# A change to a kernel

A Trainium2 kernel in Tile. Each change is traced through the code before it is run; then its result is given, and at the end why.

## The reference

~~~python
import numpy as np
import jax
import jax.numpy as jnp
def _softmax(x, axis=-1):
    return jax.nn.softmax(x, axis=axis)
def _gelu(x):
    return jax.nn.gelu(x, approximate=True)
def _silu(x):
    return jax.nn.silu(x)
def _sigmoid(x):
    return jax.nn.sigmoid(x)
def _layernorm(x, axis=-1, eps=1e-05):
    m = jnp.mean(x, axis=axis, keepdims=True)
    v = jnp.var(x, axis=axis, keepdims=True)
    return (x - m) / jnp.sqrt(v + eps)
def _scatter_add(tgt, idx, src, axis=0):
    return tgt.at[idx].add(src)
def _segment_sum(src, seg, n):
    return jax.ops.segment_sum(src, seg, n)
kernel_name = 'mk_seq_preln_d1_jaxref_r4_f66671'
def setup_inputs(seed: int=0):
    np.random.seed(seed)
    _w = jnp.asarray
    def _L0_attn_setup():
        import jax, jax.numpy as jnp
        import numpy as np
        import math
        N_HEAD = 16
        N_EMBD = 256
        HEAD_D = N_EMBD // N_HEAD
        BASE = 2500
        def rope(Y):
            d = Y.shape[-1]
            t = Y.shape[-2]
            theta = BASE ** (-2.0 * jnp.arange(d // 2, dtype=Y.dtype) / d)
            theta2 = jnp.concatenate([theta, theta], axis=0)
            pos = jnp.arange(1, t + 1, dtype=Y.dtype)
            C = pos[:, None] * theta2[None, :]
            cos, sin = (jnp.cos(C), jnp.sin(C))
            Y2 = jnp.concatenate([-Y[..., d // 2:], Y[..., :d // 2]], axis=-1)
            return Y * cos + Y2 * sin
        key = jax.random.key(seed)
        ks = jax.random.split(key, 9)
        s = 0.02
        x = jax.random.normal(ks[0], (4, 512, N_EMBD), dtype=jnp.float32)
        Wq = jax.random.normal(ks[1], (N_EMBD, N_EMBD), dtype=jnp.float32) * s
        bq = jnp.zeros((N_EMBD,), dtype=jnp.float32)
        Wk = jax.random.normal(ks[2], (N_EMBD, N_EMBD), dtype=jnp.float32) * s
        bk = jnp.zeros((N_EMBD,), dtype=jnp.float32)
        Wv = jax.random.normal(ks[3], (N_EMBD, N_EMBD), dtype=jnp.float32) * s
        bv = jnp.zeros((N_EMBD,), dtype=jnp.float32)
        Wo = jax.random.normal(ks[4], (N_EMBD, N_EMBD), dtype=jnp.float32) * s
        bo = jnp.zeros((N_EMBD,), dtype=jnp.float32)
        return {'x': x, 'Wq': Wq, 'bq': bq, 'Wk': Wk, 'bk': bk, 'Wv': Wv, 'bv': bv, 'Wo': Wo, 'bo': bo}
    _L0_attn_in = _L0_attn_setup()
    def _L0_ffn_setup():
        import jax, jax.numpy as jnp
        import numpy as np
        BLOCK = 16
        _GRID = jnp.array([0.0, 0.5, 1.0, 1.5, 2.0, 3.0, 4.0, 6.0], dtype=jnp.float32)
        _MID = jnp.array([0.25, 0.75, 1.25, 1.75, 2.5, 3.5, 5.0], dtype=jnp.float32)
        def fp4_quant_dequant(x):
            shape = x.shape
            xb = x.reshape(shape[:-1] + (shape[-1] // BLOCK, BLOCK))
            scale = jnp.max(jnp.abs(xb), axis=-1, keepdims=True) / 6.0
            scale = jnp.maximum(scale, jnp.float32(1e-12))
            xn = xb / scale
            idx = jnp.searchsorted(_MID, jnp.abs(xn))
            q = _GRID[idx] * jnp.sign(xn) * scale
            return q.reshape(shape)
        def fp4_linear(x, w):
            xq = fp4_quant_dequant(x)
            wq = fp4_quant_dequant(w)
            return jnp.einsum('bsk,nk->bsn', xq, wq)
        key = jax.random.key(seed)
        k1, k2, k3, k4 = jax.random.split(key, 4)
        H, I = (256, 704)
        x = jax.random.normal(k1, (4, 1024, H), dtype=jnp.float32)
        w_gate = jax.random.normal(k2, (I, H), dtype=jnp.float32) * 0.02
        w_up = jax.random.normal(k3, (I, H), dtype=jnp.float32) * 0.02
        w_down = jax.random.normal(k4, (H, I), dtype=jnp.float32) * 0.02
        return {'x': x, 'w_gate': w_gate, 'w_up': w_up, 'w_down': w_down}
    _L0_ffn_in = _L0_ffn_setup()
    _d = {'L0_attn_x': _L0_attn_in['x'], 'L0_attn_Wq': _L0_attn_in['Wq'], 'L0_attn_bq': _L0_attn_in['bq'], 'L0_attn_Wk': _L0_attn_in['Wk'], 'L0_attn_bk': _L0_attn_in['bk'], 'L0_attn_Wv': _L0_attn_in['Wv'], 'L0_attn_bv': _L0_attn_in['bv'], 'L0_attn_Wo': _L0_attn_in['Wo'], 'L0_attn_bo': _L0_attn_in['bo'], 'L0_ffn_w_gate': _L0_ffn_in['w_gate'], 'L0_ffn_w_up': _L0_ffn_in['w_up'], 'L0_ffn_w_down': _L0_ffn_in['w_down']}
    _x0 = _d['L0_attn_x']
    _d['L0_attn_x'] = jax.random.normal(jax.random.fold_in(jax.random.key(seed), 1), (2, 2048, 256), dtype=_x0.dtype)
    del _x0
    return _d
def reference(L0_attn_x, L0_attn_Wq, L0_attn_bq, L0_attn_Wk, L0_attn_bk, L0_attn_Wv, L0_attn_bv, L0_attn_Wo, L0_attn_bo, L0_ffn_w_gate, L0_ffn_w_up, L0_ffn_w_down):
    def _L0_attn_ref(x, Wq, bq, Wk, bk, Wv, bv, Wo, bo):
        import jax, jax.numpy as jnp
        import numpy as np
        import math
        N_HEAD = 16
        N_EMBD = 256
        HEAD_D = N_EMBD // N_HEAD
        BASE = 2500
        def rope(Y):
            d = Y.shape[-1]
            t = Y.shape[-2]
            theta = BASE ** (-2.0 * jnp.arange(d // 2, dtype=Y.dtype) / d)
            theta2 = jnp.concatenate([theta, theta], axis=0)
            pos = jnp.arange(1, t + 1, dtype=Y.dtype)
            C = pos[:, None] * theta2[None, :]
            cos, sin = (jnp.cos(C), jnp.sin(C))
            Y2 = jnp.concatenate([-Y[..., d // 2:], Y[..., :d // 2]], axis=-1)
            return Y * cos + Y2 * sin
        b, t, _ = x.shape
        def split_heads(y):
            return y.reshape(b, t, N_HEAD, HEAD_D).transpose(0, 2, 1, 3)
        q = split_heads(x @ Wq.T + bq)
        k = split_heads(x @ Wk.T + bk)
        v = split_heads(x @ Wv.T + bv)
        q, k = (rope(q), rope(k))
        scale = math.sqrt(HEAD_D)
        att = jnp.einsum('bhqd,bhkd->bhqk', q, k) / scale
        mask = jnp.tril(jnp.ones((t, t), dtype=bool))
        att = jnp.where(mask, att, -jnp.inf)
        att = jax.nn.softmax(att, axis=-1)
        y = jnp.einsum('bhqk,bhkd->bhqd', att, v)
        y = y.transpose(0, 2, 1, 3).reshape(b, t, N_EMBD)
        return y @ Wo.T + bo
    def _L0_ffn_ref(x, w_gate, w_up, w_down):
        import jax, jax.numpy as jnp
        import numpy as np
        BLOCK = 16
        _GRID = jnp.array([0.0, 0.5, 1.0, 1.5, 2.0, 3.0, 4.0, 6.0], dtype=jnp.float32)
        _MID = jnp.array([0.25, 0.75, 1.25, 1.75, 2.5, 3.5, 5.0], dtype=jnp.float32)
        def fp4_quant_dequant(x):
            shape = x.shape
            xb = x.reshape(shape[:-1] + (shape[-1] // BLOCK, BLOCK))
            scale = jnp.max(jnp.abs(xb), axis=-1, keepdims=True) / 6.0
            scale = jnp.maximum(scale, jnp.float32(1e-12))
            xn = xb / scale
            idx = jnp.searchsorted(_MID, jnp.abs(xn))
            q = _GRID[idx] * jnp.sign(xn) * scale
            return q.reshape(shape)
        def fp4_linear(x, w):
            xq = fp4_quant_dequant(x)
            wq = fp4_quant_dequant(w)
            return jnp.einsum('bsk,nk->bsn', xq, wq)
        gate = fp4_linear(x, w_gate)
        y = fp4_linear(x, w_up)
        h = jax.nn.silu(gate) * y
        return fp4_linear(h, w_down)
    x = L0_attn_x
    x = x + _L0_attn_ref(_layernorm(x, axis=-1), L0_attn_Wq, L0_attn_bq, L0_attn_Wk, L0_attn_bk, L0_attn_Wv, L0_attn_bv, L0_attn_Wo, L0_attn_bo)
    x = x + _L0_ffn_ref(_layernorm(x, axis=-1), L0_ffn_w_gate, L0_ffn_w_up, L0_ffn_w_down)
    return x
_drawn_inputs = setup_inputs
def setup_inputs(seed=0):
    import zlib
    import numpy as np
    out = dict(_drawn_inputs(seed))
    spreads = {'L0_attn_bq': (0.0, 0.8),
     'L0_attn_bk': (0.0, 0.8),
     'L0_attn_bv': (0.0, 0.3),
     'L0_attn_bo': (0.0, 0.1)}
    factors = {'L0_attn_Wq': 8.0, 'L0_attn_Wk': 8.0, 'L0_attn_Wv': 8.0}
    for name, (base, spread) in spreads.items():
        noise = np.random.default_rng([zlib.crc32(name.encode()), seed]).standard_normal(out[name].shape)
        drawn = base * np.exp(spread * noise) if base else spread * noise
        out[name] = jnp.asarray(drawn.astype(out[name].dtype))
    for name, factor in factors.items():
        out[name] = (out[name] * factor).astype(out[name].dtype)
    return out
~~~

## The kernel

This version passes the check below. Parts that the changes do not touch are left out, as marked.

~~~python
from contextlib import ExitStack
import concourse.bass as bass
import concourse.tile as tile
from concourse import mybir
from concourse._compat import with_exitstack
from concourse.masks import make_identity
F32 = mybir.dt.float32
F32R = mybir.dt.float32r
BF16 = mybir.dt.bfloat16
I32 = mybir.dt.int32
AF = mybir.ActivationFunctionType
ALU = mybir.AluOpType
AX = mybir.AxisListType
PSUM = bass.MemoryType.PSUM
P = 128
N_HEAD = 16
HD = 16
SLOT = 32
STRIP = 64
GROUP = 4
NG = N_HEAD // GROUP
NDUO = N_HEAD // 2
AUG = HD + 1
ROPE_BASE = 2500
LN_EPS = 1e-5
NEG = -1.0e30
CH = 512
TPC = CH // P
BLOCK = 16
ORDERED = (
# ... lines 31 to 35 left out
MAGIC = 1.5 * 2.0**22
EXPONENT = 0x7F800000
NUDGE = 1.0 - 1.5 * 2.0**-23
def merged(*lists):
    lists = [x for x in lists if x]
    done = [0] * len(lists)
    out = []
    while any(d < len(x) for d, x in zip(done, lists)):
        i = min(
            (i for i in range(len(lists)) if done[i] < len(lists[i])),
            key=lambda i: (done[i] + 0.5) / len(lists[i]),
        )
        out.append(lists[i][done[i]])
        done[i] += 1
    return out
# ... lines 51 to 68 left out
):
    nc = tc.nc
    B, T, E = x.shape
    I = w_gate.shape[0]
    NT = T // P
    NC = T // CH
    KE = E // P
    KI = -(-I // P)
    IH = I // 2
    NBLK = E // P
    DUOS = NDUO // NBLK
    HEADS = N_HEAD // NBLK
    const = ctx.enter_context(tc.tile_pool(name="const", bufs=1))
    qry = ctx.enter_context(tc.tile_pool(name="qry", bufs=5))
    spill = ctx.enter_context(
        tc.tile_pool(name="spill", bufs=4, space=bass.MemoryType.DRAM)
    )
    att = ctx.enter_context(tc.tile_pool(name="att", bufs=2))
    exps = ctx.enter_context(tc.tile_pool(name="exps", bufs=4))
    pre = ctx.enter_context(tc.tile_pool(name="pre", bufs=1))
    ffn = ctx.enter_context(tc.tile_pool(name="ffn", bufs=2))
    ps_s = ctx.enter_context(tc.tile_pool(name="ps_s", bufs=3, space=PSUM))
    ps_a = ctx.enter_context(tc.tile_pool(name="ps_a", bufs=1, space=PSUM))
    ps_m = ctx.enter_context(tc.tile_pool(name="ps_m", bufs=1, space=PSUM))
    ident = const.tile([P, P], F32, name="ident")
    make_identity(nc, ident)
    def triangle(name, sign):
        full = pre.tile([P, 2, P], F32, tag="xnT", name="tri")
        nc.gpsimd.memset(full, 0.0)
        for strip in range(2):
            part = full[strip * STRIP : (strip + 1) * STRIP]
            nc.gpsimd.affine_select(
                out=part,
                in_=part,
                compare_op=ALU.is_ge,
                fill=NEG,
                base=0,
                pattern=[[-sign * STRIP, 2], [sign, P]],
                channel_multiplier=-sign,
            )
        t = const.tile([P, 2, P], BF16, name=name)
        nc.vector.tensor_copy(t, full)
        return t
    mask_q = triangle("mask_q", 1)
    mask_k = triangle("mask_k", -1)
    pick = const.tile([P, STRIP], BF16, name="pick")
    for strip in range(2):
        rows = slice(strip * STRIP, (strip + 1) * STRIP)
        nc.vector.tensor_copy(pick[rows], ident[rows, rows])
    less = []
    for d in range(2):
        flat = pre.tile([P, P], F32, tag="cs", name="flat")
        nc.gpsimd.memset(flat, 0.0)
        for h in range(2):
            r = STRIP * h + SLOT * d
            nc.gpsimd.memset(flat[r : r + SLOT], -1.0)
        t = const.tile([P, P], F32R, name=f"less{d}")
        nc.vector.tensor_copy(t, flat)
        less.append(t)
    minus_half = const.tile([P, 1], F32, name="minus_half")
    nc.gpsimd.memset(minus_half, -0.5)
    mslots = const.tile([P, TPC, GROUP, SLOT], F32, name="mslots")
    nc.gpsimd.memset(mslots, 0.0)
    bqk = const.tile([P, 2, 2, NBLK], F32, name="bqk")
    brows = pre.tile([4 * NBLK, P], F32, tag="xn", name="brows", bufs=3)
    for i, vec in enumerate((bq, bk)):
        plain = vec.rearrange("(n o) -> n o", n=NBLK)
        nc.scalar.dma_start(brows[i * NBLK : (i + 1) * NBLK], plain)
        rows = brows[(2 + i) * NBLK : (3 + i) * NBLK]
        for s in range(2):
            nc.scalar.dma_start(
                rows.rearrange("n (h s e) -> n h s e", s=2, e=HD // 2)[:, :, s],
                plain.rearrange("n (h s e) -> n h s e", s=2, e=HD // 2)[:, :, 1 - s],
            )
    bvb = const.tile([P, E], F32, name="bvb")
    bob = const.tile([P, E], F32, name="bob")
# ... lines 145 to 147 left out
    for c in range(NC):
        for blk in range(NBLK):
            kTs[c, blk] = const.tile([P, DUOS, CH], F32R, name=f"kT{c}_{blk}")
            v = const.tile([P, TPC * HEADS * AUG + HD], F32, name=f"v{c}_{blk}")
            vs[c, blk] = v
    wqkT = const.tile([P, KE, 2, 2, E], F32, name="wqkT")
    wvT = const.tile([P, KE, E], F32, name="wvT")
    woT = const.tile([P, KE, E], F32, name="woT")
    wgT = const.tile([P, KE, I], F32, name="wgT")
    wuT = const.tile([P, KE, I], F32, name="wuT")
    wdT = const.tile([P, KI, E], F32, name="wdT")
    def small(cols, name):
        return ps_m.tile([P, CH], F32, tag="pm", name=name)[:, :cols]
    last = {}
    seen = 0
    def in_order():
# ... lines 164 to 166 left out
        for ins in reversed(made):
            if len(new) == len(made) - seen:
                break
            new.append(ins)
        for ins in reversed(new):
            if ins.engine not in ORDERED:
                continue
            if ins.engine in last:
                tc.add_manual_dep(
                    ins,
                    last[ins.engine],
                    mybir.DependencyInfo(
                        mybir.DependencyClass.NoSync, mybir.DependencyReason.DATA
                    ),
                    reason="order of tracing",
                )
            last[ins.engine] = ins.name
        seen = len(made)
    def deviation(pool, src):
        stats = pool.tile([P, 6], F32, tag="stats", name="stats")
        mv = pool.tile([P, 2], F32, tag="mv", name="mv")
        ve = pool.tile([P, 1], F32, tag="ve", name="ve")
        rstd = pool.tile([P, 1], F32, tag="rstd", name="rstd")
        nc.vector.bn_stats(stats, src)
        nc.vector.bn_aggr(mv, stats)
        nc.gpsimd.tensor_scalar(ve, mv[:, 1:2], LN_EPS, 1.0, ALU.add, ALU.mult)
        nc.gpsimd.tensor_tensor(rstd, ve, minus_half, ALU.pow)
        return mv, rstd
    def normed(dst, src, mv, rstd):
        nc.vector.tensor_scalar(dst, src, mv[:, 0:1], rstd, ALU.subtract, ALU.mult)
    def fp4(src, engine=nc.gpsimd, step_of=None):
        r, n = src.shape
        nb = n // BLOCK
        def blocks(t):
            return t.rearrange("p (n k) -> p n k", k=BLOCK)
        def spread(t):
            return t.unsqueeze(2).to_broadcast([r, nb, BLOCK])
        scale = ffn.tile([P, nb], F32, tag=f"scale{n}", name="scale")[:r]
        def scaled():
            inv = ffn.tile([P, nb], F32, tag=f"inv{n}", name="inv")[:r]
            nc.vector.tensor_reduce(
                scale, blocks(src), AX.X, ALU.max, apply_absolute_value=True
            )
            nc.vector.tensor_scalar(scale, scale, 1.0 / 6.0, 1e-12, ALU.mult, ALU.max)
            nc.vector.reciprocal(inv, scale)
            nc.gpsimd.tensor_scalar(inv, inv, NUDGE, 1.0, ALU.mult, ALU.mult)
            engine.tensor_tensor(blocks(src), blocks(src), spread(inv), ALU.mult)
        def rounded():
            if step_of:
                step = step_of("step")[:r, :n]
            else:
                step = ffn.tile([P, I], F32, tag="step", name="step", bufs=1)[:r, :n]
            nc.vector.tensor_scalar(
                step.bitcast(I32), src.bitcast(I32), EXPONENT, None, ALU.bitwise_and
            )
            nc.vector.tensor_scalar(step, step, 1.0, MAGIC, ALU.max, ALU.mult)
            engine.tensor_tensor(src, src, step, ALU.add)
            engine.tensor_tensor(src, src, step, ALU.subtract)
            engine.tensor_tensor(blocks(src), blocks(src), spread(scale), ALU.mult)
        return scaled, rounded
    def load_plain(w, tag, pool=pre):
        raw = pool.tile([P, KE, E], F32, tag=tag, name="wraw")
        nc.sync.dma_start(raw, w.rearrange("(r p) i -> p r i", p=P))
        return raw
    def transpose_plain(raw, put):
        pt = small(KE * E, "ptw").rearrange("p (k r o) -> p k r o", k=KE, r=KE)
        for k in range(KE):
            for r in range(KE):
                nc.tensor.transpose(pt[:, k, r, :], raw[:, r, k * P : (k + 1) * P], ident)
        put(pt.rearrange("p k r o -> p k (r o)"))
    def put_exchanged(i):
        def put(pt):
            nc.scalar.copy(wqkT[:, :, i, 0, :], pt)
            for k in range(KE):
                dst = wqkT[:, k, i, 1, :].rearrange("p (h s e) -> p h s e", s=2, e=HD // 2)
                src = pt[:, k].rearrange("p (h s e) -> p h s e", s=2, e=HD // 2)
                for s in range(2):
                    nc.scalar.copy(dst[:, :, s], src[:, :, 1 - s])
        return put
    def load_rounded(w, row, rows, col, cols, put):
        st = {}
        def load():
            raw = ffn.tile([P, E], F32, tag="xn", name="wr", bufs=2)[:rows, :cols]
            nc.sync.dma_start(raw, w[row : row + rows, col : col + cols])
            st["raw"] = raw
            st["scaled"], st["rounded"] = fp4(raw)
        def turn():
            pt = small(KE * P, "ptr").rearrange("p (k o) -> p k o", k=KE)
            for k in range(0, cols, P):
                n = min(P, cols - k)
                nc.tensor.transpose(
                    pt[:n, k // P, :rows], st["raw"][:, k : k + n], ident[:rows, :rows]
                )
            put(pt)
        return [
            (0, load),
            (3, lambda: st["scaled"]()),
            (2, lambda: st["rounded"]()),
            (4, turn),
        ]
    def weight_items():
        items = []
        for w, wT in ((w_gate, wgT), (w_up, wuT)):
            for row in range(0, I, P):
                rows = min(P, I - row)
                def put(pt, wT=wT, row=row, rows=rows):
                    nc.scalar.copy(wT[:, :, row : row + rows], pt[:, :, :rows])
                items.append(load_rounded(w, row, rows, 0, E, put))
        for row in range(0, E, P):
            for col in range(0, I, E):
                cols = min(E, I - col)
                def put(pt, row=row, col=col, cols=cols):
                    for k in range(0, cols, P):
                        n = min(P, cols - k)
                        nc.scalar.copy(
                            wdT[:n, (col + k) // P, row : row + P], pt[:n, k // P, :]
                        )
                items.append(load_rounded(w_down, row, P, col, cols, put))
        return items
    xnTs, qTs = {}, {}
    def norm_steps(b, c):
        st = {}
        def load(i):
            t = c * TPC + i
            if i == 0:
                xnTs[b, c] = pre.tile([P, KE, CH], F32, tag="xnT", name="xnT")
            st[i] = pre.tile([P, E], F32, tag="xn", name="xin", bufs=3)
            nc.sync.dma_start(st[i], x[b, t * P : (t + 1) * P, :])
        def spread(i):
            st[i] = st[i], *deviation(pre, st[i])
        def norm(i):
            st[i], *by = st[i]
            normed(st[i], st[i], *by)
        def turn(i):
            pt = small(KE * P, "ptx").rearrange("p (k o) -> p k o", k=KE)
            for k in range(KE):
                nc.tensor.transpose(pt[:, k, :], st[i][:, k * P : (k + 1) * P], ident)
            nc.scalar.copy(xnTs[b, c][:, :, i * P : (i + 1) * P], pt)
# ... lines 305 to 310 left out
    def project_steps(b, c, blk):
        cols = slice(blk * P, (blk + 1) * P)
        st = {}
        def begin():
            if b == 0:
                nc.gpsimd.memset(vs[c, blk], 1.0)
            st["cs"] = pre.tile([P, 2, CH], F32, tag="cs", name="cs")
            nc.sync.dma_start(
                st["cs"].rearrange("p s q -> p (s q)"),
                rope[:, c * 2 * CH : (c + 1) * 2 * CH],
            )
        def product(i):
            xnT = xnTs[b, c]
            pj = ps_s.tile([P, 2, CH], F32, tag="ps", name="pj")
            t1 = pre.tile([P, CH], F32, tag="t1", name="t1")
            t2 = pre.tile([P, CH], F32R, tag="t2", name="t2")
# ... lines 327 to 346 left out
        def laid_out(i):
            t1, t2 = st["turned"]
            high = pre.tile([P, CH], F32R, tag="high", name="high")
            nc.scalar.copy(high, t1)
            nc.gpsimd.tensor_tensor(t2, t1, high.bitcast(F32), ALU.subtract)
            parts = spill.tile([DUOS, 2, 2, HD, CH], F32, tag="parts", name="parts")
# ... lines 353 to 357 left out
            if i == 0:
                for half in range(2):
                    qTs[b, c, 2 * blk + half] = qry.tile(
# ... lines 361 to 380 left out
        def values():
            pv = small(CH, "pv").rearrange("p (i o) -> p i o", i=TPC)
            for i in range(TPC):
                for k in range(KE):
                    nc.tensor.matmul(
                        pv[:, i, :],
                        lhsT=xnTs[b, c][:, k, i * P : (i + 1) * P],
                        rhs=wvT[:, k, cols],
                        start=(k == 0),
                        stop=(k == KE - 1),
                    )
            nc.vector.tensor_tensor(
                vs[c, blk][:, : TPC * HEADS * AUG].rearrange(
                    "p (i h e) -> p i h e", i=TPC, e=AUG
                )[:, :, :, 1:],
                pv.rearrange("p i (h e) -> p i h e", e=HD),
                bvb[:, cols]
                .rearrange("p (h e) -> p h e", e=HD)
                .unsqueeze(1)
                .to_broadcast([P, TPC, HEADS, HD]),
                ALU.add,
            )
        return [
            (0, begin),
            (4, lambda: product(0)),
            (5, lambda: laid_out(0)),
            (4, lambda: product(1)),
            (5, lambda: laid_out(1)),
            (1, values),
        ]
    def strips(t, h, *rest):
        return t[(slice(STRIP * h, STRIP * (h + 1)), *rest)]
    def masked(sc, h, col, mask):
        for half in range(2):
            at = STRIP * half
            nc.tensor.matmul(
                sc[:, h, col + at : col + at + STRIP],
                lhsT=strips(mask, h, half),
                rhs=strips(pick, h),
                start=False,
                stop=(half == 1),
            )
    maxima = {}
    def max_steps(b, c, g):
        steps = []
        st = {}
        def one(i, kc, d):
            qT = qTs[b, c, g]
            kT = kTs[kc, g // 2]
            if "mx" not in st:
                st["mx"] = att.tile([P, TPC, 2, 2], F32, tag="mx", name="mx")
            if (kc, d) == (0, 0) and c:
                st["parts"] = att.tile([P, 2, 2, NC], F32, tag="parts", name="parts", bufs=3)
            duo = 2 * (g % 2) + d
            cols = CH if kc < c else (i + 1) * P
            sc = ps_s.tile([P, 2, CH], F32, tag="ps", name="sc")
            for h in range(2):
                nc.tensor.matmul(
                    sc[:, h, :cols],
                    lhsT=strips(qT, h, d, slice(i * P, (i + 1) * P)),
                    rhs=strips(kT, h, duo, slice(0, cols)),
                    start=True,
                    stop=(kc < c),
                )
            if kc == c:
                for h in range(2):
                    masked(sc, h, cols - P, mask_q)
            dst = st["mx"][:, i, :, d : d + 1] if c == 0 else st["parts"][:, :, d, kc : kc + 1]
            nc.vector.tensor_reduce(dst, sc[:, :, :cols], AX.X, ALU.max)
            if c and (kc, d) == (c, 1):
                nc.vector.tensor_reduce(
                    st["mx"][:, i].rearrange("p h d -> p (h d)"),
                    st["parts"][:, :, :, : c + 1].rearrange("p h d k -> p (h d) k"),
                    AX.X,
                    ALU.max,
                )
        def split():
            mx = st["mx"].rearrange("p i h d -> p i (h d)")
            nc.vector.tensor_copy(mslots[:, :, :, 0].bitcast(F32R), mx)
            nc.vector.tensor_tensor(mslots[:, :, :, 1], mx, mslots[:, :, :, 0], ALU.subtract)
        def turn():
            pt = small(CH, "ptm").rearrange("p (i q) -> p i q", i=TPC)
            for i in range(TPC):
                nc.tensor.transpose(
                    pt[:, i, :], mslots[:, i].rearrange("p s d -> p (s d)"), ident
                )
            mT = att.tile([P, CH], F32R, tag="mT", name="mT")
            nc.scalar.copy(mT, pt.rearrange("p i q -> p (i q)"))
            maxima[b, c, g] = mT
        for i in range(TPC):
            for kc in range(c + 1):
                for d in range(2):
                    steps.append(lambda i=i, kc=kc, d=d: one(i, kc, d))
        return steps, split, turn
    rows = {}
    def value_steps(b, c, g):
        nk = TPC * (c + 1)
        st = {}
        def offset(j):
            return max(0, j - TPC * c) * P
        def score(j, d):
            qT = qTs[b, c, g]
            kT = kTs[j // TPC, g // 2]
            mT = maxima[b, c, g]
            off = offset(j)
            duo = 2 * (g % 2) + d
            sc = ps_s.tile([P, 2, CH], F32, tag="ps", name="sx")
            ex = exps.tile([P, 2, CH], F32, tag="ex", name="ex")
            st[j, d] = ex
            jj = (j % TPC) * P
            for h in range(2):
                nc.tensor.matmul(
                    sc[:, h, off:],
                    lhsT=strips(kT, h, duo, slice(jj, jj + P)),
                    rhs=strips(qT, h, d, slice(off, CH)),
                    start=True,
                    stop=False,
                )
            for h in range(2):
                nc.tensor.matmul(
                    sc[:, h, off:],
                    lhsT=strips(less[d], h),
                    rhs=strips(mT, h, slice(off, CH)),
                    start=False,
                    stop=(j < TPC * c),
                )
            if j >= TPC * c:
                for h in range(2):
                    masked(sc, h, off, mask_k)
            nc.scalar.activation(ex[:, :, off:], sc[:, :, off:], AF.Exp, scale=HD**-0.5)
        def weigh(j):
            if j == 0:
                st["av"] = ps_a.tile([P, CH], F32, tag="av", name="av")
            v = vs[j // TPC, g // 2]
            off = offset(j)
            for d in range(2):
                for h in range(2):
                    s = 2 * d + h
                    at = ((j % TPC) * HEADS + GROUP * (g % 2) + s) * AUG
                    nc.tensor.matmul(
                        st["av"][SLOT * s : SLOT * (s + 1), off:],
                        lhsT=v[:, at : at + SLOT],
                        rhs=st[j, d][:, h, off:],
                        start=(j == 0),
                        stop=(j == nk - 1),
                    )
        def close():
            st["avs"] = att.tile([P, CH], F32, tag="avs", name="avs", bufs=1)
            nc.scalar.copy(st["avs"], st["av"])
        def divide():
            pt = small(CH, "pty").rearrange("p (i s d) -> p i s d", i=TPC, s=GROUP)
            for i in range(TPC):
                nc.tensor.transpose(
                    pt[:, i].rearrange("p s d -> p (s d)"),
                    st["avs"][:, i * P : (i + 1) * P],
                    ident,
                )
            den = att.tile([P, TPC, GROUP, 1], F32, tag="den", name="den")
            nc.vector.reciprocal(den, pt[:, :, :, 0:1])
            if g == 0:
                rows[b, c] = att.tile([P, TPC, E], F32, tag="y", name="y")
# ... lines 542 to 558 left out
        return steps, divide
    def transposed(src, dst):
        n = src.shape[1]
        for k0 in range(0, n, CH):
            pt = small(CH, "pth").rearrange("p (k o) -> p k o", o=P)
            full = min(TPC, (n - k0) // P)
            rest = min(CH, n - k0) - full * P
            for k in range(full + (rest > 0)):
                m = P if k < full else rest
                at = k0 + k * P
                nc.tensor.transpose(pt[:m, k, :], src[:, at : at + m], ident)
            k1 = k0 // P
            nc.scalar.copy(dst[:, k1 : k1 + full, :], pt[:, :full, :])
            if rest:
                nc.scalar.copy(dst[:rest, k1 + full, :], pt[:rest, full, :])
    def ffn_steps(b, c, i, last=False):
        st = {}
        t = c * TPC + i
        own = None
        def token(slot, tag, bufs):
            nonlocal own
            if not last:
                return ffn.tile([P, E], F32, tag=tag, name=tag, bufs=bufs)
            if own is None:
                own = qry.tile([P, TPC, E], F32, tag="qT", name="own")
            return own[:, slot, :]
        def wide(tag):
            if not last:
                return ffn.tile([P, KI * P], F32, tag=tag, name=tag, bufs=1)
            return exps.tile([P, 2 * CH], F32, tag="ex", name=tag)[:, : KI * P]
        def load():
            st["x0"] = token(0, "x0", 1)
            nc.sync.dma_start(st["x0"], x[b, t * P : (t + 1) * P, :])
        def turn_attended():
            nc.gpsimd.tensor_tensor(st["x0"], st["x0"], bob, ALU.add)
            st["yT"] = token(1, "xT", 2).rearrange("p (k o) -> p k o", k=KE)
            transposed(rows[b, c][:, i, :], st["yT"])
        def attended():
            po = small(E, "po")
            for k in range(KE):
                nc.tensor.matmul(
                    po,
                    lhsT=st["yT"][:, k, :],
# ... lines 602 to 605 left out
            st["x1"] = token(2, "x1", 2)
            nc.vector.tensor_tensor(st["x1"], po, st["x0"], ALU.add)
            st["by"] = deviation(ffn, st["x1"])
        def scaled():
            st["xn"] = token(3, "xn", 2)
            normed(st["xn"], st["x1"], *st["by"])
            first, st["rounded"] = fp4(
                st["xn"], step_of=(lambda _: token(0, "x0", 1)) if last else None
            )
            first()
        def turn_normed():
            st["xrT"] = token(1, "xT", 2).rearrange("p (k o) -> p k o", k=KE)
            transposed(st["xn"], st["xrT"])
        def gated(wT, what):
            pg = ps_s.tile([P, 2, CH], F32, tag="ps", name="pg")
            for half in range(2):
                for k in range(KE):
                    nc.tensor.matmul(
                        pg[:, half, :IH],
                        lhsT=st["xrT"][:, k, :],
                        rhs=wT[:, k, half * IH : (half + 1) * IH],
                        start=(k == 0),
                        stop=(k == KE - 1),
                    )
            if what == "gate":
                st["h"] = wide("h")[:, :I].rearrange("p (a n) -> p a n", a=2)
                nc.scalar.activation(st["h"], pg[:, :, :IH], AF.Tanh, scale=0.5)
                nc.vector.scalar_tensor_tensor(
                    st["h"], st["h"], 1.0, pg[:, :, :IH], ALU.add, ALU.mult
                )
            else:
                nc.vector.scalar_tensor_tensor(
                    st["h"], pg[:, :, :IH], 0.5, st["h"], ALU.mult, ALU.mult
                )
        def scaled_gated():
            st["hf"] = st["h"].rearrange("p a n -> p (a n)")
            first, st["rounded"] = fp4(
                st["hf"], nc.vector if last else nc.gpsimd, wide if last else None
            )
            first()
        def turn_gated():
            st["hrT"] = wide("hrT").rearrange("p (k o) -> p k o", k=KI)
            transposed(st["hf"][:, :CH], st["hrT"])
        def turn_rest():
            transposed(st["hf"][:, CH:], st["hrT"][:, TPC:, :])
        def down():
            po = small(E, "pd")
            for k in range(KI):
                n = min(P, I - k * P)
                nc.tensor.matmul(
                    po,
                    lhsT=st["hrT"][:n, k, :],
# ... lines 658 to 660 left out
                )
            nc.vector.tensor_tensor(st["x1"], po, st["x1"], ALU.add)
            nc.sync.dma_start(out[b, t * P : (t + 1) * P, :], st["x1"])
        return [
            (0, load),
            (3, turn_attended),
            (1.5, attended),
            (3, scaled),
            (2, lambda: st["rounded"]()),
            (4, turn_normed),
            (1.5, lambda: gated(wgT, "gate")),
            (2, lambda: gated(wuT, "up")),
            (2, scaled_gated),
            (3, lambda: st["rounded"]()),
            (6, turn_gated),
            (1, turn_rest),
            (1.5, down),
        ]
    order = [(b, c) for b in range(B) for c in range(NC)]
    slots = NG * len(order)
    def run(steps):
        for step in steps:
            step()
            in_order()
    def placed(steps, lo, hi):
        lags = [lag for lag, _ in steps]
        lags[0] = 0
        at, out = 0, []
        for lag, step in zip(lags, (step for _, step in steps)):
            at += lag
            out.append((lo + (hi - lo) * at / max(sum(lags), 1), step))
        return out
    place = [0]
    for n in range(slots + 1):
        cost = 0.4 * (order[n // NG][1] + 1) if n < slots else 0
        if n:
            cost += 0.6 * (order[(n - 1) // NG][1] + 1)
        place.append(place[-1] + cost)
    main = []
    left, before, behind, divides = [], [], [], []
    for n in range(slots + 1):
        now, end = [], []
        if n < slots:
            now, split, turn = max_steps(*order[n // NG], n % NG)
            end = [split]
        lead = merged(now[:4], behind)
# ... lines 707 to 723 left out
        at, use = place[2 * m - 2], place[2 * m]
# ... lines 725 to 748 left out
    at = 0
    for k in range(len(order) - 1):
        lo = max(at, ready[k])
        last_k = NC - 1 if k < NC - 1 else len(order) - 1
        until = ready[last_k] if k < NC - 1 else end
        at = lo + (until - lo) / (last_k - k)
        if NG * k + 10 < slots:
            at = min(at, lo + (place[NG * k + 10] - lo) / 0.85)
        share = (at - lo) / TPC
        for i in range(TPC):
            side += placed(
                ffn_steps(*order[k], i), lo + i * share, lo + (i + 1.25) * share
            )
    rest = [step for _, step in norm_steps(*order[0])]
    run([rest[0]])
    raw_q = load_plain(wq, "t1")
    run(rest[1:3])
    steps = [step for _, step in project_steps(*order[0], 0)]
    raw_k = load_plain(wk, "high")
    run([steps[0]])
    raw_v = load_plain(wv, "t2")
    transpose_plain(raw_q, put_exchanged(0))
    pt = small(4 * NBLK, "ptb")
    nc.tensor.transpose(pt, brows, ident[: 4 * NBLK, : 4 * NBLK])
    nc.scalar.copy(bqk.rearrange("p a b c -> p (a b c)"), pt)
    run(rest[3:])
    transpose_plain(raw_k, put_exchanged(1))
    run([steps[1]])
    transpose_plain(raw_v, lambda pt: nc.scalar.copy(wvT, pt))
    run(steps[2:])
    run(step for _, step in sorted(main + side, key=lambda at: at[0]))
    tail = []
    at = [0, 0, 1.5, 5.5, 8, 11, 12, 14.5, 17.3, 20, 26.7, 27.2, 28.2]
    for i in range(TPC):
        for n, (_, step) in enumerate(ffn_steps(*order[-1], i, True)):
            tail.append((at[n] + i * (3.5 if n < 6 else 9.5), step))
    run(step for _, step in sorted(tail, key=lambda at: at[0]))
def rope_table(t):
    import numpy as np
    half = HD // 2
    theta = np.float32(ROPE_BASE) ** (
        np.float32(-2.0) * np.arange(half, dtype=np.float32) / np.float32(HD)
    )
    theta = np.concatenate([theta, theta]).astype(np.float32)
    angle = np.arange(1, t + 1, dtype=np.float32)[:, None] * theta[None, :]
    sign = np.where(np.arange(HD) < half, -1.0, 1.0).astype(np.float32)
    both = np.stack([np.cos(angle), np.sin(angle) * sign], axis=1).astype(np.float32)
    both = both.reshape(t // CH, CH, 2, HD).transpose(3, 0, 2, 1).reshape(HD, -1)
    return np.ascontiguousarray(np.tile(both, (P // HD, 1)))
_INS = [
# ... lines 799 to 811 left out
def kernel(**inputs):
# ... lines 813 to 822 left out
    for name, a in given.items():
        arrays[f"in_{name}_dram"] = a
        args.append(
            nc.dram_tensor(
# ... lines 827 to 829 left out
    args.append(
        nc.dram_tensor("out_0_dram", shape, _mybir.dt.float32, kind="ExternalOutput").ap()
# ... lines 832 to 837 left out
~~~

## The check

Each version is built for the chip and then run in the instruction-level simulator with its race detector on. The run must end, and the outputs must be finite and agree with the reference within bounds. A version can fail by a data race, a semaphore race, a deadlock, NaN or inf, wrong values, a read of memory that it has not written, or a refusal by the build. The simulator fills memory that was never written with NaN and refuses most reads of bytes that still belong to an earlier tile. Tile gives a tile its slot at its first write; tiles of one tag take their slots in the order in which the code first writes them, while other ready work may be reordered; a deadlock over slots is found when the kernel is built. The race detector takes semaphore waits and drains, with what follows from them, as order. Queue order serves between TensorE's matmuls and transposes, except in the row-tile case below; on another engine it does not order a compute instruction's write after an earlier compute instruction's read, whatever the distance. It also counts as data races, when nothing orders them, two engines on one PSUM bank and 32-partition quadrant, reads included; two matmuls from different row tiles of one tiling mode into one bank and quadrant; and two Pool instructions in which different Q7 cores both read or both write the same 16 partitions, the cores being counted from each operand's start partition. A wait on an engine's compute instruction covers its earlier compute instructions. Most reads of SBUF or PSUM bytes last written under another tensor's name are refused, padding included.

## Change 1, to the kernel above

~~~diff
--- before.py
+++ after.py
@@ -92,29 +92,17 @@
     ps_m = ctx.enter_context(tc.tile_pool(name="ps_m", bufs=1, space=PSUM))
     ident = const.tile([P, P], F32, name="ident")
     make_identity(nc, ident)
-    def triangle(name, sign):
-        full = pre.tile([P, 2, P], F32, tag="xnT", name="tri")
-        nc.gpsimd.memset(full, 0.0)
-        for strip in range(2):
-            part = full[strip * STRIP : (strip + 1) * STRIP]
-            nc.gpsimd.affine_select(
-                out=part,
-                in_=part,
-                compare_op=ALU.is_ge,
-                fill=NEG,
-                base=0,
-                pattern=[[-sign * STRIP, 2], [sign, P]],
-                channel_multiplier=-sign,
-            )
-        t = const.tile([P, 2, P], BF16, name=name)
-        nc.vector.tensor_copy(t, full)
-        return t
-    mask_q = triangle("mask_q", 1)
-    mask_k = triangle("mask_k", -1)
-    pick = const.tile([P, STRIP], BF16, name="pick")
-    for strip in range(2):
-        rows = slice(strip * STRIP, (strip + 1) * STRIP)
-        nc.vector.tensor_copy(pick[rows], ident[rows, rows])
+    ahead = const.tile([P, P], F32, name="ahead")
+    nc.gpsimd.memset(ahead, 0.0)
+    nc.gpsimd.affine_select(
+        out=ahead,
+        in_=ahead,
+        compare_op=ALU.is_ge,
+        fill=NEG,
+        base=0,
+        pattern=[[-1, P]],
+        channel_multiplier=1,
+    )
     less = []
     for d in range(2):
         flat = pre.tile([P, P], F32, tag="cs", name="flat")
@@ -197,6 +185,7 @@
     def fp4(src, engine=nc.gpsimd, step_of=None):
         r, n = src.shape
         nb = n // BLOCK
+        st = {}
         def blocks(t):
             return t.rearrange("p (n k) -> p n k", k=BLOCK)
         def spread(t):
@@ -211,19 +200,22 @@
             nc.vector.reciprocal(inv, scale)
             nc.gpsimd.tensor_scalar(inv, inv, NUDGE, 1.0, ALU.mult, ALU.mult)
             engine.tensor_tensor(blocks(src), blocks(src), spread(inv), ALU.mult)
-        def rounded():
+        def moved():
             if step_of:
                 step = step_of("step")[:r, :n]
             else:
                 step = ffn.tile([P, I], F32, tag="step", name="step", bufs=1)[:r, :n]
+            st["step"] = step
             nc.vector.tensor_scalar(
                 step.bitcast(I32), src.bitcast(I32), EXPONENT, None, ALU.bitwise_and
             )
             nc.vector.tensor_scalar(step, step, 1.0, MAGIC, ALU.max, ALU.mult)
             engine.tensor_tensor(src, src, step, ALU.add)
-            engine.tensor_tensor(src, src, step, ALU.subtract)
+        def back():
+            engine.tensor_tensor(src, src, st["step"], ALU.subtract)
+        def unscaled():
             engine.tensor_tensor(blocks(src), blocks(src), spread(scale), ALU.mult)
-        return scaled, rounded
+        return scaled, moved, back, unscaled
     def load_plain(w, tag, pool=pre):
         raw = pool.tile([P, KE, E], F32, tag=tag, name="wraw")
         nc.sync.dma_start(raw, w.rearrange("(r p) i -> p r i", p=P))
@@ -249,7 +241,7 @@
             raw = ffn.tile([P, E], F32, tag="xn", name="wr", bufs=2)[:rows, :cols]
             nc.sync.dma_start(raw, w[row : row + rows, col : col + cols])
             st["raw"] = raw
-            st["scaled"], st["rounded"] = fp4(raw)
+            st["fp4"] = fp4(raw)
         def turn():
             pt = small(KE * P, "ptr").rearrange("p (k o) -> p k o", k=KE)
             for k in range(0, cols, P):
@@ -260,9 +252,11 @@
             put(pt)
         return [
             (0, load),
-            (3, lambda: st["scaled"]()),
-            (2, lambda: st["rounded"]()),
-            (4, turn),
+            (3, lambda: st["fp4"][0]()),
+            (2, lambda: st["fp4"][1]()),
+            (1, lambda: st["fp4"][2]()),
+            (1, lambda: st["fp4"][3]()),
+            (2, turn),
         ]
     def weight_items():
         items = []
@@ -410,16 +404,6 @@
         ]
     def strips(t, h, *rest):
         return t[(slice(STRIP * h, STRIP * (h + 1)), *rest)]
-    def masked(sc, h, col, mask):
-        for half in range(2):
-            at = STRIP * half
-            nc.tensor.matmul(
-                sc[:, h, col + at : col + at + STRIP],
-                lhsT=strips(mask, h, half),
-                rhs=strips(pick, h),
-                start=False,
-                stop=(half == 1),
-            )
     maxima = {}
     def max_steps(b, c, g):
         steps = []
@@ -429,8 +413,10 @@
             kT = kTs[kc, g // 2]
             if "mx" not in st:
                 st["mx"] = att.tile([P, TPC, 2, 2], F32, tag="mx", name="mx")
-            if (kc, d) == (0, 0) and c:
-                st["parts"] = att.tile([P, 2, 2, NC], F32, tag="parts", name="parts", bufs=3)
+            if (kc, d) == (0, 0):
+                st["parts"] = att.tile(
+                    [P, 2, 2, NC + 1], F32, tag="parts", name="parts", bufs=3
+                )
             duo = 2 * (g % 2) + d
             cols = CH if kc < c else (i + 1) * P
             sc = ps_s.tile([P, 2, CH], F32, tag="ps", name="sc")
@@ -440,17 +426,33 @@
                     lhsT=strips(qT, h, d, slice(i * P, (i + 1) * P)),
                     rhs=strips(kT, h, duo, slice(0, cols)),
                     start=True,
-                    stop=(kc < c),
-                )
-            if kc == c:
-                for h in range(2):
-                    masked(sc, h, cols - P, mask_q)
-            dst = st["mx"][:, i, :, d : d + 1] if c == 0 else st["parts"][:, :, d, kc : kc + 1]
-            nc.vector.tensor_reduce(dst, sc[:, :, :cols], AX.X, ALU.max)
-            if c and (kc, d) == (c, 1):
+                    stop=True,
+                )
+            parts = st["parts"]
+            full = cols if kc < c else cols - P
+            if full:
+                at = kc if kc < c else NC
+                nc.vector.tensor_reduce(
+                    parts[:, :, d, at : at + 1], sc[:, :, :full], AX.X, ALU.max
+                )
+            if kc < c:
+                return
+            for h in range(2):
+                over = st["mx"][:, i, h, d : d + 1] if c == 0 else parts[:, h, d, c : c + 1]
+                nc.vector.tensor_tensor_reduce(
+                    out=att.tile([P, P], F32, tag="void", name="void", bufs=1),
+                    in0=sc[:, h, full:cols],
+                    in1=ahead,
+                    scale=1.0,
+                    scalar=parts[:, h, d, NC : NC + 1] if full else NEG,
+                    op0=ALU.add,
+                    op1=ALU.max,
+                    accum_out=over,
+                )
+            if c and d:
                 nc.vector.tensor_reduce(
                     st["mx"][:, i].rearrange("p h d -> p (h d)"),
-                    st["parts"][:, :, :, : c + 1].rearrange("p h d k -> p (h d) k"),
+                    parts[:, :, :, : c + 1].rearrange("p h d k -> p (h d) k"),
                     AX.X,
                     ALU.max,
                 )
@@ -502,12 +504,20 @@
                     lhsT=strips(less[d], h),
                     rhs=strips(mT, h, slice(off, CH)),
                     start=False,
-                    stop=(j < TPC * c),
-                )
+                    stop=True,
+                )
+            nc.scalar.activation(ex[:, :, off:], sc[:, :, off:], AF.Exp, scale=HD**-0.5)
             if j >= TPC * c:
-                for h in range(2):
-                    masked(sc, h, off, mask_k)
-            nc.scalar.activation(ex[:, :, off:], sc[:, :, off:], AF.Exp, scale=HD**-0.5)
+                edge = ex[:, :, off : off + P]
+                nc.gpsimd.affine_select(
+                    out=edge,
+                    in_=edge,
+                    compare_op=ALU.is_ge,
+                    fill=0.0,
+                    base=0,
+                    pattern=[[0, 2], [1, P]],
+                    channel_multiplier=-1,
+                )
         def weigh(j):
             if j == 0:
                 st["av"] = ps_a.tile([P, CH], F32, tag="av", name="av")
@@ -609,10 +619,10 @@
         def scaled():
             st["xn"] = token(3, "xn", 2)
             normed(st["xn"], st["x1"], *st["by"])
-            first, st["rounded"] = fp4(
+            st["fp4"] = fp4(
                 st["xn"], step_of=(lambda _: token(0, "x0", 1)) if last else None
             )
-            first()
+            st["fp4"][0]()
         def turn_normed():
             st["xrT"] = token(1, "xT", 2).rearrange("p (k o) -> p k o", k=KE)
             transposed(st["xn"], st["xrT"])
@@ -639,10 +649,8 @@
                 )
         def scaled_gated():
             st["hf"] = st["h"].rearrange("p a n -> p (a n)")
-            first, st["rounded"] = fp4(
-                st["hf"], nc.vector if last else nc.gpsimd, wide if last else None
-            )
-            first()
+            st["fp4"] = fp4(st["hf"], nc.vector if last else nc.gpsimd, wide if last else None)
+            st["fp4"][0]()
         def turn_gated():
             st["hrT"] = wide("hrT").rearrange("p (k o) -> p k o", k=KI)
             transposed(st["hf"][:, :CH], st["hrT"])
@@ -666,13 +674,17 @@
             (3, turn_attended),
             (1.5, attended),
             (3, scaled),
-            (2, lambda: st["rounded"]()),
-            (4, turn_normed),
+            (2, lambda: st["fp4"][1]()),
+            (1, lambda: st["fp4"][2]()),
+            (1, lambda: st["fp4"][3]()),
+            (2, turn_normed),
             (1.5, lambda: gated(wgT, "gate")),
             (2, lambda: gated(wuT, "up")),
             (2, scaled_gated),
-            (3, lambda: st["rounded"]()),
-            (6, turn_gated),
+            (3, lambda: st["fp4"][1]()),
+            (1.5, lambda: st["fp4"][2]()),
+            (1.5, lambda: st["fp4"][3]()),
+            (3, turn_gated),
             (1, turn_rest),
             (1.5, down),
         ]
@@ -778,10 +790,10 @@
     run(steps[2:])
     run(step for _, step in sorted(main + side, key=lambda at: at[0]))
     tail = []
-    at = [0, 0, 1.5, 5.5, 8, 11, 12, 14.5, 17.3, 20, 26.7, 27.2, 28.2]
+    at = [0, 0, 1.5, 5.5, 8, 8.1, 8.2, 11, 12, 14.5, 17.3, 20, 20.1, 20.2, 26.7, 27.2, 28.2]
     for i in range(TPC):
         for n, (_, step) in enumerate(ffn_steps(*order[-1], i, True)):
-            tail.append((at[n] + i * (3.5 if n < 6 else 9.5), step))
+            tail.append((at[n] + i * (3.5 if n < 8 else 9.5), step))
     run(step for _, step in sorted(tail, key=lambda at: at[0]))
 def rope_table(t):
     import numpy as np
~~~

### Trace

1. The hunks in order.
- Masks: `triangle`, `mask_q`, `mask_k` and `pick` go; a const fp32 tile `ahead` [128,128] is built on GpSimd.
- `fp4`: `rounded` splits into `moved`, `back`, `unscaled`; the `step` tile (tag "step", bufs=1) is passed through `st`.
- `load_rounded`: six steps instead of four.
- `masked` is removed.
- `one`: `parts` gets NC+1 = 5 columns, also for c = 0; the diagonal block goes through `tensor_tensor_reduce` with `ahead`, a "void" tile (bufs=1) and `accum_out`.
- `score`: no mask matmuls; Exp runs on the unmasked `sc`, then a Pool `affine_select` zeroes part of `ex`.
- `ffn_steps`: 17 steps instead of 13, new lags.
- Tail: `at` has 17 entries, the stride changes at n < 8.

2. Does `ahead` have the right sign? In `one`, `lhsT` is `qT`, so partition p is the query and column j the key. The select value is p − j, kept where `is_ge` 0, so NEG lands where key > query. The old `mask_q` held NEG at [p', m] where m − p' − 64·half < 0, the same triangle once transposed by the matmul. The memset and the select cover the same 128 partitions from partition 0, so each Q7 core touches its own 16.

3. Who writes `parts` column NC before its read? For i = 0, kc = c: cols = 128, full = 0, the scalar is `NEG`, column 4 is not read. For i = 1: cols = 256, full = 128, `tensor_reduce` writes `parts[:, :, d, 4:5]` and then `scalar=parts[:, h, d, NC : NC + 1]` reads it. For c = 3, d = 1, the last reduce reads columns 0 to 3: 0 to 2 come from kc < c, 3 from `accum_out`, for both h and d. For c = 0, `over` writes all four entries of `mx[:, i]`. For c = 0, i = 0, `parts` is declared and never written, so it takes no slot. The instruction has one PSUM tensor input and one SBUF input; `scalar` and `over` are SBUF. Whether the builder accepts `tensor_tensor_reduce` in this form, the Trainium skill does not say. "void" adds 512 B, and `ahead` (512 B) replaces 1152 B of masks.

4. Accumulation groups. In `one`, each `sc[:, h]` is one 2 KiB bank with a single start-and-stop matmul. In `score`, h = 0 and h = 1 are row tiles 0–63 and 64–127 writing banks 0 and 1 of `sc`: start, then stop. Different row tiles use different banks.

5. Edge mask in `score`. Here partition p is the key and the column is the query from `off`. The value is col − p with step 0 over h; kept where query ≥ key, else 0.0. The direction is right, and the Pool operand `ex` is SBUF.

6. Can Exp overflow now? Before, `masked(sc, h, off, mask_k)` added −1e30 ahead of the activation. Now Exp sees (s − m)/4 for future keys, with m the causal maximum. fp32 overflows above about 88.7. Normalised x has unit variance; Wq entries have spread 0.16, so a q element has spread 0.16·16 = 2.56, about 2.7 with bias; k likewise. The dot over 16 dims has spread 2.7·2.7·4 ≈ 29, or 7.3 after the scale. For the first query, m is a single score, so the difference has spread about 10, perhaps 17 for a large q. Reaching 88 needs over five such spreads on the few early queries. Overflow is unlikely, and the entries are overwritten by the fill.

7. The split of `rounded`: how long is the "step" slot held? `ffn.tile([P, I], F32, tag="step", name="step", bufs=1)` is first written in `moved` and last read in `back`. Before, both lay in one step, so no second user came between. Now, if two streams trace moved(A), moved(B), back(A), then moved(B) needs the slot that back(A) frees. `in_order` chains traced instructions per engine for engines in `ORDERED` (contents left out). B's `engine.tensor_tensor(src, src, step, ALU.add)` on GpSimd would precede A's subtract on GpSimd, and wait on B's step, which waits on A's subtract: a cycle.

8. Adjacent tiles of the main FFN. The lags sum to 0+3+1.5+3+2+1+1+2+1.5+2+2+3+1.5+1.5+3+1+1.5 = 30.5. Cumulative: first moved 9.5, back 10.5; second moved 22, back 23.5. A tile spans 1.25 shares, so the next tile is offset by 30.5/1.25 = 24.4 units. Its first moved is at 33.9, after 23.5. Within a chunk, and across chunks since `lo = max(at, ready[k])`, the windows stay apart.

9. Other tags at that offset. `x0` (bufs=1): written at 0, read at 4.5. `h` (bufs=1): written at 15, last read at `turn_rest` 29; next written at 39.4. `xT`, `x1`, `xn` have two slots; `x1` of tile i ends at 30.5, tile i+1 writes at 28.9, tile i+2 at 53.3. None is overcommitted.

10. Weight items against each other and the FFN. `load_rounded` calls `fp4(raw)` with no `step_of`, so it uses the same single slot. Lags are 0, 3, 2, 1, 1, 2, sum 9 as before: moved at 5, back at 6, turn at 9. There are 6 + 6 + 6 = 18 items. Their placement lies in lines 725 to 748, left out. With "xn" at bufs=2, at most two items can be live; a second moved falls in [5, 6] only if items are offset by under 1 unit of 9, which would also put more than two loads live. The first FFN tile reads `wgT` and shares "xn", so the weights largely precede it; an overlap there cannot be computed from printed lines.

11. The tail. First fp4: moved at 8 + 3.5i, back at 8.1 + 3.5i; the step is `token(0, "x0", 1)`, slot 0 of the tile's own `own`, already consumed by `attended`. Second fp4: moved at 20 + 9.5i, back 20.1, unscaled 20.2; step is `wide("step")` from "ex" (bufs=4). Other tail events: 8+3.5i and so on give 8, 11.5, 15, 18.5, with `turn_normed` at 11, 14.5, 18, 21.5; gate at 12, 21.5, 31, 40.5. Nothing falls between 20 and 20.2, 29.5 and 29.7, 39 and 39.2. Index 7 is `turn_normed`, index 8 the gate, matching `n < 8` to the old `n < 6`. The order equals the old tail, and "ex" holds h(i), h(i+1), step, hrT at most.

12. Neighbours on Pool. The new select waits on ACT's Exp and is awaited by `weigh`. Pool instructions traced earlier wait only on earlier-traced work, provided steps 8 to 10 hold. `weigh(j)` reads `st[j, d][:, h, off:]`, written in full by Exp; Tile tracks the select's write to the same tile. The placing of `score` against `weigh` is partly left out.

13. Weighing. No printed line gives a certain fault. The riskiest change is the longer hold on the one "step" slot; for the FFN it is closed by `lo + (i + 1.25) * share`, which gives 33.9 against 23.5, while weight placement is unseen. Next come a refusal of `tensor_tensor_reduce` and an overflow in Exp, both merely possible. The forecast is a pass, with deadlock the likeliest failure otherwise.

Verdict before the run: it passes the check (chance of passing: 62 in 100).

### Result

The version produced NaN or inf.

~~~text
NonfiniteError: dt.float32@sx_477_set:[[1024, 128], [1, 1024]]_acted has 2 nonfinite elements, 0.00152587890625%
~~~

## Trying a fix

The message names an activation on an `sx` tile, the score tile of `score`. Two elements are nonfinite; 0.00152587890625% of 128 x 1024 = 131072 is two, so both halves of 512 columns were activated: `off` is 0. Step 6 saw the route and dismissed it as unlikely. The change removed `masked(sc, h, off, mask_k)` and runs Exp on raw scores, with the select behind it. The maximum in `mT` is causal, so it does not bound future keys: Exp of (s - m)/4 leaves fp32 once s - m passes about 355. The select overwrites the value too late. Only columns `off : off + P` with `j >= TPC * c` hold future keys; elsewhere m bounds s. A repair must bound that block before Exp without altering causal scores. A minimum in PSUM does so and keeps the mask matmuls out and the select in.

~~~diff
--- before.py
+++ after.py
@@ -507,4 +507,7 @@
                     stop=True,
                 )
+            if j >= TPC * c:
+                near = sc[:, :, off : off + P]
+                nc.vector.tensor_scalar(near, near, 64.0, None, ALU.min)
             nc.scalar.activation(ex[:, :, off:], sc[:, :, off:], AF.Exp, scale=HD**-0.5)
             if j >= TPC * c:
~~~

With s - m held to at most 64, Exp yields at most e^16 in the diagonal block, and the select zeroes the future keys. Causal entries sit at or just above zero by rounding at most, so the minimum leaves them alone. The write is fp32 in PSUM and Tile orders it between the matmuls and Exp. No memory is added. Remaining risks are the extra Vector link in the traced order and a wrong value or race that the stopped run had not reached. Chance of passing: 85 in 100.

The patched version passed the check.

The run confirms the bound before Exp: the patched version passed, though it was not run on a chip. The patch cures the fault and keeps the mask matmuls out and the Pool select in. It adds a Vector instruction between the matmuls and Exp on diagonal blocks. The forecast's "Causal entries sit at or just above zero by rounding at most" is false: they lie at or below zero, apart from rounding, and many far below.

## Why change 1 failed

The deciding rule comes from the message: an activation's result is checked as produced, before a later instruction can overwrite it. Before the change, `masked(sc, h, off, mask_k)` added `NEG` to future keys ahead of the Exp, so their results were 0 whatever `mT` covered.

On a chip, likely only the checker objects: if both elements lie in the masked triangle, `fill=0.0` replaces them before `weigh` reads `ex` (not run).

The trace in hindsight. Step 6 reached the right line and closed it wrongly: "Overflow is unlikely, and the entries are overwritten by the fill." Its spreads (2.7, 29, 7.3) do make such a gap look rare, and the printed numbers do not explain its size, yet two results were nonfinite.

The step let an estimate stand in for a bound. It also assumed that only the final content of `ex` counts, although the check lists NaN or inf as a failure of its own. Step 13 then ranked overflow among the failures that were "merely possible" and named deadlock the likeliest.

The "step" slot deadlock of step 7 did not arise: the failing version was built and reached the simulator, and the patched version, which keeps the split of `rounded`, passed. Both built with `tensor_tensor_reduce`, so the refusal left open in step 3 did not occur. The counts in steps 3 and 8 to 11 hold.

To carry over. When a causal mask moves from before the Exp to after it, check whether the subtracted maximum still covers every element that the Exp evaluates. If it covers only the allowed keys, the other arguments need a bound of their own before the Exp, such as the minimum here; a later fill does not help a check made on the activation's result.
